# A change to a kernel

A Trainium2 kernel in Tile for eight cores. Each change is traced through the code before it is run; then its result is given, and at the end why.

## The inputs

From the reference program:

~~~python
kernel_name = 'mk_decoder_preln_d1_seqx_r4_18d151'
~~~

The reference program's inputs, by name, type and shape, before any split over the cores:

~~~text
x: bfloat16 [2, 512, 256]
ctx_512: bfloat16 [2, 1024, 128]
L0_attn_Wq: bfloat16 [256, 256]
L0_attn_Wkv: bfloat16 [128, 256]
L0_attn_Wproj: bfloat16 [256, 256]
L0_xattn_Wq: bfloat16 [256, 1024]
L0_xattn_Wk: bfloat16 [128, 1024]
L0_xattn_Wv: bfloat16 [128, 1024]
L0_xattn_Wo: bfloat16 [1024, 256]
L0_xattn_bo: bfloat16 [256]
L0_ffn_gate_weight: bfloat16 [32, 256]
L0_ffn_e_score_correction_bias: bfloat16 [32]
L0_ffn_experts_gate_up: bfloat16 [32, 256, 256]
L0_ffn_experts_down: bfloat16 [32, 256, 128]
L0_ffn_shared_gate_w: bfloat16 [256, 256]
L0_ffn_shared_up_w: bfloat16 [256, 256]
L0_ffn_shared_down_w: bfloat16 [256, 256]
~~~

## The kernel

This version passes the check below.

~~~python
from contextlib import ExitStack
import numpy as np
import ml_dtypes
from concourse import bass, mybir
F32 = mybir.dt.float32
BF = mybir.dt.bfloat16
HF = mybir.dt.float16
FR = mybir.dt.float32r
ACT = mybir.ActivationFunctionType
ALU = mybir.AluOpType
AX = mybir.AxisListType
CORES = ("core_a", "core_b", "hbm")
def input_shard_spec():
    return {
        "x": ("core_a", None, None),
        "ctx_512": ("core_a", None, None),
        "L0_ffn_experts_gate_up": (CORES, None, None),
        "L0_ffn_experts_down": (CORES, None, None),
    }
def _tables():
    p = np.arange(128)
    identity = np.eye(128, dtype=np.float32)
    k, q = p[:, None], p[None, :]
    own = np.where(k <= q, 0.0, -30000.0)
    halo = np.where(k > q, 0.0, -30000.0)
    bf = np.concatenate([identity, own, halo], 1).astype(ml_dtypes.bfloat16)
    theta = 1.0 / 10000.0 ** (np.arange(0, 16, 2, dtype=np.float32) / 16)
    def cs(pos):
        f = np.outer(pos.astype(np.float32), theta)
        return (
            np.concatenate([np.cos(f), np.cos(f)], 1),
            np.concatenate([-np.sin(f), np.sin(f)], 1),
        )
    co, so = cs(p + 128)
    ch, sh = cs(p)
    cos = np.concatenate([np.tile(co, (1, 20)), np.tile(ch, (1, 4))], 1)
    sin = np.concatenate([np.tile(so, (1, 20)), np.tile(sh, (1, 4))], 1)
    hf = np.concatenate([identity, cos, sin], 1).astype(np.float16)
    valid = np.zeros((128, 4), np.float32)
    valid[:, 0] = -30000.0
    return bf, hf, valid
def kernel(tc, ins, outs):
    nc = tc.nc
    out = outs[0]
    bf_np, hf_np, valid_np = _tables()
    bf_dram = nc.inline_tensor(bf_np, name="const_bf")
    hf_dram = nc.inline_tensor(hf_np, name="const_hf")
    valid_dram = nc.inline_tensor(valid_np, name="const_valid")
    PE, DVE, ACTE = mybir.EngineType.PE, mybir.EngineType.DVE, mybir.EngineType.Activation
    def after(later, earlier, why="order"):
        tc.add_manual_dep(
            later.ins, earlier.ins.name, mybir.DependencyInfo(mybir.DependencyClass.NoSync, mybir.DependencyReason.DATA), reason=why
        )
    with (
        tc.sbuf_pool(name="sb", bufs=1) as sb,
        tc.sbuf_pool(name="wk", bufs=3) as wk,
        tc.psum_pool(name="ps", bufs=1) as ps,
        ExitStack() as es,
    ):
        def bank(tag="p", dtype=F32):
            return ps.tile([128, 512 if dtype in (F32, FR) else 1024], dtype, tag=tag, bufs={"p": 2, "t": 1, "acc": 1}[tag], name="bank_" + tag)
        def bank2(dtype=F32):
            return ps.tile([128, 2, 512 if dtype == F32 else 1024], dtype, tag="S", bufs=2, name="bank2")
        order = ExitStack()
        order.enter_context(tc.manual_schedule(engines={PE, DVE, ACTE}))
        onesb = sb.tile([128, 512], BF, name="onesb")
        nc.vector.memset(onesb[:], 1.0)
        zrow = sb.tile([1, 512], HF, name="zrow")
        nc.vector.memset(zrow[:], 0.0)
        pid = nc.vector.partition_id()
        cbf = sb.tile([128, 384], BF, name="cbf")
        nc.sync.dma_start(out=cbf[:, 0:128], in_=bf_dram[:, 0:128])
        def load(name, src, shape, eng, dtype=BF):
            t = sb.tile(shape, dtype, name=name)
            eng.dma_start(out=t[:], in_=src)
            return t
        wqn = load("wqn", ins["L0_attn_Wq"].rearrange("(c p) i -> p c i", p=128), [128, 2, 256], nc.scalar)
        wkvn = load("wkvn", ins["L0_attn_Wkv"][:, :], [128, 256], nc.sync)
        xb = load("xb", ins["x"].rearrange("b (k p) c -> p (b k) c", p=128), [128, 4, 256], nc.scalar)
        chf = sb.tile([128, 896], HF, name="chf")
        idb, ownm, halom = cbf[:, 0:128], cbf[:, 128:256], cbf[:, 256:384]
        idh, cos, sin = chf[:, 0:128], chf[:, 128:512], chf[:, 512:896]
        nc.scalar.dma_start(out=chf[:], in_=hf_dram[:, :])
        nc.sync.dma_start(out=cbf[:, 128:384], in_=bf_dram[:, 128:384])
        hball = load("hball", valid_dram[:, :], [128, 4], nc.sync, F32)
        ctx = load("ctx", ins["ctx_512"].rearrange("b (p c) d -> p (b c) d", p=128), [128, 8, 128], nc.sync)
        gun = load("gun", ins["L0_ffn_experts_gate_up"].rearrange("e (c p) h -> p e c h", p=128), [128, 4, 2, 256], nc.sync)
        dnn = load("dnn", ins["L0_ffn_experts_down"].rearrange("e (c p) i -> p e c i", p=128), [128, 4, 2, 128], nc.sync)
        wpn = load("wpn", ins["L0_attn_Wproj"].rearrange("(c p) i -> p c i", p=128), [128, 2, 256], nc.sync)
        wkn = load("wkn", ins["L0_xattn_Wk"][:, :], [128, 1024], nc.sync)
        wqx = load("wqx", ins["L0_xattn_Wq"].rearrange("(c p) i -> p c i", p=128), [128, 2, 1024], nc.sync)
        sgn = load("sgn", ins["L0_ffn_shared_gate_w"].rearrange("(c p) i -> p c i", p=128), [128, 2, 256], nc.sync)
        sun = load("sun", ins["L0_ffn_shared_up_w"].rearrange("(c p) i -> p c i", p=128), [128, 2, 256], nc.sync)
        sdn = load("sdn", ins["L0_ffn_shared_down_w"].rearrange("(c p) i -> p c i", p=128), [128, 2, 256], nc.sync)
        xoh = sb.tile([128, 2, 256], BF, name="xoh")
        xo, xh = xoh[:, 0, :], xoh[:, 1, :]
        hb = sb.tile([128, 1], F32, name="hb")
        eps = sb.tile([128, 2], F32, name="eps")
        nc.gpsimd.memset(eps[:, 0:1], 1e-5)
        nc.gpsimd.memset(eps[:, 1:2], 1e-18)
        nc.scalar.preload_act_table_set("natural_log_exp_and_others")
        idr = sb.tile([128, 128], FR, name="idr")
        nc.gpsimd.tensor_copy(out=idr[:], in_=idb)
        idr = idr[:]
        qkpad = sb.tile([128, 6, 4, 32], HF, name="qkpad")
        nc.gpsimd.memset(qkpad[:], 0.0)
        vaug = sb.tile([128, 2, 4, 17], HF, name="vaug")
        nc.gpsimd.memset(vaug[:, :, :, 16:17], 1.0)
        v = sb.tile([128, 8, 16, 65], HF, name="v")
        nc.gpsimd.memset(v[:, :, :, 64:65], 1.0)
        wv = load("wv", ins["L0_xattn_Wv"][:, :], [128, 1024], nc.gpsimd, FR)
        bo = load("bo", ins["L0_xattn_bo"][:].unsqueeze(0), [1, 256], nc.gpsimd)
        gwn = load("gwn", ins["L0_ffn_gate_weight"][:, :], [32, 256], nc.gpsimd)
        wo = load("wo", ins["L0_xattn_Wo"].rearrange("(c p) i -> p c i", p=128), [128, 8, 256], nc.gpsimd, FR)
        ebias = load("ebias", ins["L0_ffn_e_score_correction_bias"][:].partition_broadcast(128), [128, 32], nc.gpsimd)
        def cp(dst, src):
            nc.vector.tensor_copy(out=dst, in_=src)
        def acp(dst, src):
            nc.scalar.copy(out=dst, in_=src)
        def transposes(dst, blocks, eng, ident=None, tag="p"):
            pt = bank(tag, {id(idh): HF, id(idr): FR}.get(id(ident), BF))
            ident = idb if ident is None else ident
            n = 0
            for s in blocks:
                w = s.shape[0]
                nc.tensor.transpose(pt[:, n : n + w], s, ident[0:w, 0:w])
                n += w
            if callable(eng):
                eng(dst, pt[:, 0:n])
            else:
                for (e, lo, hi), d in zip(eng, dst):
                    e(d, pt[:, lo:hi])
        ctxT = sb.tile([128, 1024], FR, name="ctxT")
        wkT = sb.tile([128, 8, 128], FR, name="wkT")
        wpT = sb.tile([128, 2, 256], FR, name="wpT")
        mine = sb.tile([128, 4, 768], BF, name="mine")
        oall = sb.tile([128, 8, 256], BF, name="oall")
        every = sb.tile([128, 8, 4 * 768], BF, name="every")
        gwT = sb.tile([128, 2, 32], BF, name="gwT")
        shg = sb.tile([128, 2, 512], BF, name="shg")
        shd = sb.tile([128, 2, 256], BF, name="shd")
        def vunit2(*units):
            b = bank2()
            for j, (kc, half) in enumerate(units):
                nc.tensor.matmul(b[:, j, :], lhsT=ctxT[:, kc * 128 : kc * 128 + 128], rhs=wv[:, half * 512 : half * 512 + 512], start=True, stop=True)
            for j, (kc, half) in enumerate(units):
                acp(v[:, kc, half * 8 : half * 8 + 8, 0:64], b[:, j, :].rearrange("p (h d) -> p h d", d=64))
        def vhalfunit(kc, half, eng, tag="t", behind=None):
            b = bank(tag)
            mm = nc.tensor.matmul(b[:], lhsT=ctxT[:, kc * 128 : kc * 128 + 128], rhs=wv[:, half * 512 : half * 512 + 512], start=True, stop=True)
            if behind is not None:
                after(mm, behind)
            eng(v[:, kc, half * 8 : half * 8 + 8, 0:64], b[:].rearrange("p (h d) -> p h d", d=64))
        def ctx_t(eng, tag):
            transposes(ctxT[:], [ctx[:, c, :] for c in range(8)], eng, tag=tag)
        def mine_gu(e, eng, tag):
            transposes(
                mine[:, e : e + 2, 0:512],
                [gun[:, e + i, f, c * 128 : c * 128 + 128] for i in range(2) for c in range(2) for f in range(2)],
                lambda d, s: eng(d, s.rearrange("p (e f) -> p e f", e=2)),
                tag=tag,
            )
        def mine_dn(eng, tag):
            transposes(
                mine[:, :, 512:768],
                [dnn[:, e, c, :] for e in range(4) for c in range(2)],
                lambda d, s: eng(d, s.rearrange("p (e f) -> p e f", e=4)),
                tag=tag,
            )
        def wk_t(eng, tag):
            transposes(wkT[:].rearrange("p c f -> p (c f)"), [wkn[:, c * 128 : c * 128 + 128] for c in range(8)], eng, tag=tag)
        def wp_t(eng, tag):
            transposes(wpT[:].rearrange("p c f -> p (c f)"), [wpn[:, o, c * 128 : c * 128 + 128] for c in range(2) for o in range(2)], eng, tag=tag)
        def gw_t(eng, tag):
            transposes(gwT[:].rearrange("p c f -> p (c f)"), [gwn[:, c * 128 : c * 128 + 128] for c in range(2)], eng, tag=tag)
        def shg_t(eng, tag):
            transposes(
                shg[:].rearrange("p s f -> p (s f)"), [w[:, s, c * 128 : c * 128 + 128] for s in range(2) for c in range(2) for w in (sgn, sun)], eng, tag=tag
            )
        def shd_t(eng, tag):
            transposes(shd[:].rearrange("p s f -> p (s f)"), [sdn[:, o, s * 128 : s * 128 + 128] for s in range(2) for o in range(2)], eng, tag=tag)
        def stats(src, name):
            n = len(src)
            mv = sb.tile([128, n, 2], F32, name=name + "mv")
            st = sb.tile([128, n, 6], F32, name=name + "st")
            for i in range(n):
                nc.vector.bn_stats(out=st[:, i, :], in_=src[i])
            for i in range(n):
                nc.vector.bn_aggr(out=mv[:, i, :], in_=st[:, i, :])
            return mv
        acc = bank("acc")
        def warm(n):
            for _ in range(n):
                nc.tensor.matmul(acc[:], lhsT=onesb[:, 0:128], rhs=onesb[:], start=True, stop=True)
        warm(6)
        wqkvT = sb.tile([128, 2, 384], BF, name="wqkvT")
        wt = bank("p", BF)
        for c in range(2):
            for i, w in enumerate((wqn[:, 0], wqn[:, 1], wkvn[:])):
                nc.tensor.transpose(wt[:, c * 384 + i * 128 : c * 384 + i * 128 + 128], w[:, c * 128 : c * 128 + 128], idb)
        acp(wqkvT[:].rearrange("p c f -> p (c f)"), wt[:, 0:768])
        blk = pid % 4
        cp(xoh[:, 0:1, :], xb[:, bass.ds(blk, 1), :])
        cp(xoh[:, 1:2, :], xb[:, bass.ds((pid + 3) % 4, 1), :])
        xT0 = sb.tile([128, 2, 2, 128], BF, name="xT0")
        xt = bank("p", BF)
        for i, t in enumerate((xo, xh)):
            for c in range(2):
                nc.tensor.transpose(xt[:, i * 256 + c * 128 : i * 256 + c * 128 + 128], t[:, c * 128 : c * 128 + 128], idb)
        cp(xT0[:].rearrange("p i c t -> p (i c t)"), xt[:, 0:512])
        sums = bank("t")
        for c in range(2):
            nc.tensor.matmul(sums[0:1, 0:256], lhsT=onesb[:, 0:1], rhs=xT0[:, :, c, :], start=c == 0, stop=c == 1)
        mrow = sb.tile([1, 256], HF, name="mrow")
        nc.vector.tensor_scalar(out=mrow[:], in0=sums[0:1, 0:256], scalar1=-1.0 / 256.0, scalar2=None, op0=ALU.mult)
        csum_p = bank("p")
        for c in range(2):
            nc.tensor.matmul(csum_p[0:1, 0:384], lhsT=onesb[:, 0:1], rhs=wqkvT[:, c, :], start=c == 0, stop=c == 1)
        csum = sb.tile([1, 384], HF, name="csum")
        acp(csum[:], csum_p[0:1, 0:384])
        qkv = bank("p")
        parts = ((0, 320, 0, 0), (320, 384, 1, 256), (384, 448, 0, 320), (448, 512, 1, 320))
        nc.tensor.matmul(qkv[:], lhsT=zrow[:, 0:128], rhs=zrow[:], start=True, stop=False)
        for lo, hi, i, w0 in parts:
            for c in range(2):
                nc.tensor.matmul(qkv[:, lo:hi], lhsT=xT0[:, i, c, :], rhs=wqkvT[:, c, w0 : w0 + hi - lo], start=False, stop=False)
        for n, (lo, hi, i, w0) in enumerate(parts):
            nc.tensor.matmul(qkv[:, lo:hi], lhsT=mrow[:, i * 128 : i * 128 + 128], rhs=csum[:, w0 : w0 + hi - lo], start=False, stop=n == 3)
        mv = stats([xo, xh], "l1")
        lnrs = sb.tile([128, 4, 2], F32, name="lnrs")
        nc.scalar.activation(out=lnrs[:, 0, :], in_=mv[:, :, 1], func=ACT.Ln, bias=eps[:, 0:1])
        nc.scalar.activation(out=lnrs[:, 1, :], in_=lnrs[:, 0, :], func=ACT.Exp, scale=0.5)
        nc.scalar.activation(out=lnrs[:, 2, :], in_=lnrs[:, 0, :], func=ACT.Exp, scale=-0.5)
        sd, rs1 = lnrs[:, 1, :], lnrs[:, 2, :]
        epsd = sb.tile([128, 24], F32, name="epsd")
        for lo, hi, b in ((0, 20, 0), (20, 24, 1)):
            nc.vector.tensor_scalar(out=epsd[:, lo:hi], in0=sd[:, b : b + 1].to_broadcast([128, hi - lo]), scalar1=1e-6, scalar2=None, op0=ALU.mult)
        nc.vector.tensor_copy(out=hb[:], in_=hball[:, bass.ds(blk, 1)])
        t1 = sb.tile([128, 24, 16], HF, name="t1")
        t2 = sb.tile([128, 24, 16], HF, name="t2")
        qk3 = sb.tile([128, 24, 16], HF, name="qk3")
        cos3, sin3 = (a.rearrange("p (h d) -> p h d", d=16) for a in (cos, sin))
        sq = sb.tile([128, 384], F32, name="sq")
        nc.scalar.square(out=sq[:], in_=qkv[:, 0:384])
        ss = sb.tile([128, 24], F32, name="ss")
        acp(qk3[:].rearrange("p h d -> p (h d)"), qkv[:, 0:384])
        nc.vector.reduce_sum(out=ss[:], in_=sq[:].rearrange("p (h d) -> p h d", d=16), axis=AX.X)
        nc.scalar.activation(out=ss[:], in_=ss[:], func=ACT.Ln, bias=eps[:, 1:2])
        nc.scalar.activation(out=ss[:], in_=ss[:], func=ACT.Exp, scale=0.5)
        nc.vector.tensor_mul(out=t1[:], in0=qk3[:], in1=cos3)
        nc.vector.tensor_mul(out=t2[:, :, 0:8], in0=qk3[:, :, 8:16], in1=sin3[:, :, 0:8])
        nc.vector.tensor_mul(out=t2[:, :, 8:16], in0=qk3[:, :, 0:8], in1=sin3[:, :, 8:16])
        nc.vector.tensor_add(out=t1[:], in0=t1[:], in1=t2[:])
        nc.vector.tensor_add(out=ss[:], in0=ss[:], in1=epsd[:])
        rn = sb.tile([128, 24], HF, name="rn")
        with nc.allow_low_precision("norms scale fp16 operands"):
            nc.vector.reciprocal(out=rn[:], in_=ss[:])
        nc.vector.tensor_mul(
            out=qkpad[:, 0:4, :, 0:16].rearrange("p r g d -> p g r d"),
            in0=t1[:, 0:16, :].rearrange("p (g r) d -> p g r d", r=4),
            in1=rn[:, 0:16].rearrange("p (g r) -> p g r", r=4).unsqueeze(3).to_broadcast([128, 4, 4, 16]),
        )
        nc.vector.tensor_mul(
            out=qkpad[:, 4:6, :, 0:16].rearrange("p b g d -> p (b g) d"),
            in0=t1[:, 16:24, :],
            in1=rn[:, 16:24].unsqueeze(2).to_broadcast([128, 8, 16]),
        )
        for b in range(2):
            nc.scalar.activation(
                out=vaug[:, b, :, 0:16], in_=qkv[:, 384 + 64 * b : 448 + 64 * b].rearrange("p (g d) -> p g d", d=16), func=ACT.Copy, scale=rs1[:, b : b + 1]
            )
        qkT = sb.tile([128, 768], HF, name="qkT")
        P1 = sb.tile([128, 2, 4, 512], HF, tag="PA", name="P1")
        def mask(s, b):
            m = (ownm, halom)[b].unsqueeze(1).to_broadcast([128, 4, 128])
            for t in s:
                nc.tensor.matmul(t, lhsT=idb, rhs=m, start=True, stop=False)
            return s
        def score1(s, b, gp, whole):
            for j in range(2):
                g = gp * 2 + j
                nc.tensor.matmul(
                    s[j], lhsT=qkT[32 * g : 32 * g + 16, 512 + b * 128 : 640 + b * 128], rhs=qkT[32 * g : 32 * g + 16, 0:512], start=False, stop=True
                )
            for d, t in [(P1[:, b, gp * 2 : gp * 2 + 2, :], whole)] if whole is not None else [(P1[:, b, gp * 2 + j, :], s[j]) for j in range(2)]:
                nc.scalar.activation(out=d, in_=t, func=ACT.Exp, scale=0.25, bias=(0.0 if b == 0 else hb[:, 0:1]))
        def pair():
            w = bank2()
            return [w[:, 0, :], w[:, 1, :]], w[:]
        s0, w0 = pair()
        s1, w1 = pair()
        mask(s0, 0)
        mask(s1, 1)
        ctx_t(acp, "t")
        wk_t(acp, "p")
        warm(3)
        vhalfunit(0, 0, acp, "t")
        transposes(qkT[:], [qkpad[:, j, :, :].rearrange("p g d -> p (g d)") for j in range(6)], cp, idh)
        vhalfunit(1, 0, acp, "p")
        warm(1)
        score1(s0, 0, 0, w0)
        score1(s1, 1, 0, w1)
        vhalfunit(2, 0, cp, "t")
        vhalfunit(3, 0, cp, "p")
        s2, w2 = pair()
        mask(s2, 0)
        score1(s2, 0, 1, w2)
        vhalfunit(4, 0, cp, "t")
        s3, w3 = pair()
        mask(s3, 1)
        score1(s3, 1, 1, w3)
        wp_t(cp, "p")
        l1 = sb.tile([128, 16], F32, name="l1")
        yn = sb.tile([128, 256], FR, name="yn")
        yT = sb.tile([128, 256], FR, name="yT")
        def attend(y, gp, b):
            if b == 0:
                nc.tensor.matmul(y[:, 0:136], lhsT=zrow[:, 0:128], rhs=zrow[:, 0:136], start=True, stop=False)
            for g in (gp * 2, gp * 2 + 1):
                for r in range(4):
                    h = g * 4 + r - gp * 8
                    nc.tensor.matmul(
                        y[:, h * 17 : h * 17 + 17], lhsT=P1[:, b, g, r * 128 : r * 128 + 128], rhs=vaug[:, b, g, :], start=False, stop=b == 1 and h == 7
                    )
        def normalise(gp, y):
            y3 = y[:, 0:136].rearrange("p (h d) -> p h d", d=17)
            nc.vector.reciprocal(out=l1[:, gp * 8 : gp * 8 + 8], in_=y3[:, :, 16])
            nc.vector.tensor_mul(
                out=yn[:, gp * 128 : gp * 128 + 128].rearrange("p (h d) -> p h d", d=16),
                in0=y3[:, :, 0:16],
                in1=l1[:, gp * 8 : gp * 8 + 8].unsqueeze(2).to_broadcast([128, 8, 16]),
            )
            transposes(yT[:, gp * 128 : gp * 128 + 128], [yn[:, gp * 128 : gp * 128 + 128]], cp, idr)
        y0 = bank("p")
        attend(y0, 0, 0)
        attend(y0, 0, 1)
        vhalfunit(5, 0, cp, "t")
        y1 = bank("p")
        attend(y1, 1, 0)
        normalise(0, y0)
        warm(2)
        attend(y1, 1, 1)
        vunit2((6, 0), (7, 0))
        normalise(1, y1)
        vunit2((0, 1), (1, 1))
        pr = bank("p")
        for c in range(2):
            nc.tensor.matmul(pr[:, 0:256], lhsT=yT[:, c * 128 : c * 128 + 128], rhs=wpT[:, c, :], start=c == 0, stop=c == 1)
        warm(2)
        x1 = sb.tile([128, 256], F32, name="x1")
        nc.vector.tensor_add(out=x1[:], in0=pr[:, 0:256], in1=xo)
        mv = stats([x1[:]], "l2")
        mine_gu(0, cp, "t")
        rs = sb.tile([128, 2], F32, name="rs")
        nc.scalar.activation(out=rs[:, 0:1], in_=mv[:, 0, 1:2], func=ACT.Ln, bias=eps[:, 0:1])
        nc.scalar.activation(out=rs[:, 1:2], in_=rs[:, 0:1], func=ACT.Exp, scale=-0.5)
        xn2 = sb.tile([128, 256], HF, name="xn2")
        nc.vector.tensor_scalar(out=xn2[:], in0=x1[:], scalar1=mv[:, 0, 0:1], scalar2=rs[:, 1:2], op0=ALU.subtract, op1=ALU.mult)
        xn2T = sb.tile([128, 256], HF, name="xn2T")
        warm(2)
        transposes(xn2T[:], [xn2[:, c * 128 : c * 128 + 128] for c in range(2)], cp, idh)
        qT = sb.tile([128, 8, 128], FR, name="qT")
        qx = sb.tile([128, 16, 128], FR, name="qx")
        def query(hp0, n, e):
            b = bank("p")
            for i in range(n):
                hp = hp0 + i
                for c in range(2):
                    nc.tensor.matmul(
                        b[:, i * 128 : i * 128 + 128], lhsT=wqx[:, c, hp * 128 : hp * 128 + 128], rhs=xn2T[:, c * 128 : c * 128 + 128], start=c == 0, stop=c == 1
                    )
            e(qT[:, hp0 : hp0 + n, :].rearrange("p h t -> p (h t)"), b[:, 0 : n * 128])
        query(0, 2, cp)
        vunit2((2, 1), (3, 1))
        P2 = [sb.tile([128, 8, 4, 128], HF, tag="PB" if i == 0 else "PA", name=f"P2_{i}") for i in range(2)]
        o2 = sb.tile([128, 16, 64], FR, name="o2")
        oT = sb.tile([128, 8, 128], FR, name="oT")
        l2 = sb.tile([128, 16], F32, name="l2")
        def absorb(G, odd, e, tag):
            b = bank(tag)
            for i in range(2):
                hp = G * 2 + i
                nc.tensor.matmul(
                    b[:, i * 128 : i * 128 + 128], lhsT=wkT[64 * odd : 64 * odd + 64, hp, :], rhs=qT[64 * odd : 64 * odd + 64, hp, :], start=True, stop=True
                )
            e(qx[:, G * 4 + odd * 2 : G * 4 + odd * 2 + 2, :].rearrange("p h t -> p (h t)"), b[:, 0:256])
        slots = (0, 2, 1, 3)
        def scores(G, j):
            s = bank2()
            for i in range(2):
                k0 = (j * 2 + i) * 128
                nc.tensor.matmul(
                    s[:, i, :], lhsT=ctxT[:, k0 : k0 + 128], rhs=qx[:, G * 4 : G * 4 + 4, :].rearrange("p h t -> p (h t)"), start=True, stop=True
                )
            return nc.scalar.activation(
                out=P2[G % 2][:, 2 * j : 2 * j + 2].rearrange("p k h t -> p k (h t)"), in_=s[:], func=ACT.Exp, scale=0.125, bias=0.0
            )
        def pv(G, b, j):
            if j == 0:
                nc.tensor.matmul(b[:, 0:260], lhsT=zrow[:, 0:128], rhs=zrow[:, 0:260], start=True, stop=False)
            for kc in (2 * j, 2 * j + 1):
                for h in range(4):
                    p = P2[G % 2][:, kc, slots.index(h), :]
                    nc.tensor.matmul(b[:, h * 65 : h * 65 + 65], lhsT=p, rhs=v[:, kc, G * 4 + h, :], start=False, stop=kc == 7 and h == 3)
        def finish_norm(G, b):
            p3 = b[:, 0:260].rearrange("p (h d) -> p h d", d=65)
            nc.vector.reciprocal(out=l2[:, G * 4 : G * 4 + 4], in_=p3[:, :, 64])
            nc.vector.tensor_mul(
                out=o2[:, G * 4 : G * 4 + 4, :], in0=p3[:, :, 0:64], in1=l2[:, G * 4 : G * 4 + 4].unsqueeze(2).to_broadcast([128, 4, 64])
            )
        def finish_turn(G):
            transposes(
                oT[:, G * 2 : G * 2 + 2, :].rearrange("p h t -> p (h t)"),
                [o2[:, 2 * hp : 2 * hp + 2, :].rearrange("p h d -> p (h d)") for hp in (G * 2, G * 2 + 1)],
                cp,
                idr,
                tag="t",
            )
        def finish_out(G):
            if G == 0:
                nc.tensor.matmul(acc[:, 0:256], lhsT=onesb[0:1, 0:128], rhs=bo[:], start=True, stop=False)
            for hp in (G * 2, G * 2 + 1):
                nc.tensor.matmul(acc[:, 0:256], lhsT=oT[:, hp, :], rhs=wo[:, hp, :], start=False, stop=hp == 7)
        absorb(0, 0, cp, "p")
        absorb(0, 1, acp, "t")
        query(2, 4, cp)
        vunit2((4, 1), (5, 1))
        query(6, 2, acp)
        mine_gu(2, cp, "t")
        pb = [None] * 4
        turns = {0: (1, 0), 1: (1, 1), 3: (2, 0), 4: (2, 1), 7: (3, 0), 8: (3, 1)}
        for n in range(16):
            G, j = divmod(n, 4)
            scores(G, j)
            if n == 0:
                vhalfunit(6, 1, cp, "p")
            if n >= 2:
                g, jj = divmod(n - 2, 4)
                if jj == 0:
                    pb[g] = bank("p")
                pv(g, pb[g], jj)
                if jj == 3:
                    finish_norm(g, pb[g])
            if n >= 6 and n % 4 == 2:
                finish_turn(n // 4 - 1)
            if n >= 7 and n % 4 == 3:
                finish_out(n // 4 - 1)
            if n in turns:
                absorb(*turns[n], cp, "t")
            if n == 1:
                mine_dn(cp, "t")
                cc = es.enter_context(tc.collective(replica_groups=[list(range(8))], shared_outs=[every[:], oall[:]], sems=2))
                inc = cc.remote_dma_broadcast_einops(every[:], mine[:].rearrange("p e f -> p (e f)"), remote_sem=cc.sems[0], repeat="R p f -> S p R f")
                cc.wait_inc(cc.sems[0], inc, acquire=[every[:]])
            if n == 2:
                vhalfunit(7, 1, cp, "t")
        pv(3, pb[3], 2)
        pv(3, pb[3], 3)
        finish_norm(3, pb[3])
        finish_turn(3)
        finish_out(3)
        order.close()
        gw_t(acp, "t")
        shg_t(acp, "t")
        shd_t(acp, "t")
        x2 = sb.tile([128, 256], F32, name="x2")
        nc.vector.tensor_add(out=x2[:], in0=acc[:, 0:256], in1=x1[:])
        mv = stats([x2[:]], "l3")
        nc.scalar.activation(out=rs[:, 0:1], in_=mv[:, 0, 1:2], func=ACT.Ln, bias=eps[:, 0:1])
        nc.scalar.activation(out=rs[:, 1:2], in_=rs[:, 0:1], func=ACT.Exp, scale=-0.5)
        dummy = sb.tile([128, 1], F32, name="dummy")
        nc.scalar.activation(out=dummy[:], in_=rs[:, 1:2], func=ACT.Silu)
        rs = rs[:, 1:2]
        xhl = sb.tile([128, 2, 256], HF, name="xhl")
        xf = sb.tile([128, 256], F32, name="xf")
        for d in (xhl[:, 0, :], xf[:]):
            nc.vector.tensor_scalar(out=d, in0=x2[:], scalar1=mv[:, 0, 0:1], scalar2=rs[:, 0:1], op0=ALU.subtract, op1=ALU.mult)
        nc.vector.tensor_sub(out=xhl[:, 1, :], in0=xf[:], in1=xhl[:, 0, :])
        xT = sb.tile([128, 2, 2, 128], HF, name="xT")
        for i in range(2):
            transposes(xT[:, i].rearrange("p c t -> p (c t)"), [xhl[:, i, c * 128 : c * 128 + 128] for c in range(2)], cp, idh)
        lg = bank()
        for n in range(4):
            nc.tensor.matmul(lg[:, 0:32], lhsT=xT[:, n // 2, n % 2, :], rhs=gwT[:, n % 2, :], start=n == 0, stop=n == 3)
        sc = sb.tile([128, 32], F32, name="sc")
        nc.scalar.activation(out=sc[:], in_=lg[:, 0:32], func=ACT.Tanh, scale=0.5)
        nc.vector.tensor_scalar(out=sc[:], in0=sc[:], scalar1=0.5, scalar2=0.5, op0=ALU.mult, op1=ALU.add)
        sfc = sb.tile([128, 32], F32, name="sfc")
        nc.vector.tensor_add(out=sfc[:], in0=sc[:], in1=ebias[:])
        gs = sb.tile([128, 8], F32, name="gs")
        nc.vector.reduce_max(out=gs[:], in_=sfc[:].rearrange("p (g e) -> p g e", e=4), axis=AX.X)
        top = sb.tile([128, 2, 8], F32, name="top")
        nc.vector.max(out=top[:, 0, :], in_=gs[:])
        nc.vector.tensor_scalar(out=gs[:], in0=gs[:], scalar1=top[:, 0, 3:4], scalar2=None, op0=ALU.is_ge)
        nc.vector.tensor_mul(
            out=sfc[:].rearrange("p (g e) -> p g e", e=4),
            in0=sfc[:].rearrange("p (g e) -> p g e", e=4),
            in1=gs[:].unsqueeze(2).to_broadcast([128, 8, 4]),
        )
        nc.vector.max(out=top[:, 1, :], in_=sfc[:])
        cw = sb.tile([128, 32], F32, name="cw")
        wsum = sb.tile([128, 1], F32, name="wsum")
        nc.vector.scalar_tensor_tensor(out=cw[:], in0=sfc[:], scalar=top[:, 1, 5:6], in1=sc[:], op0=ALU.is_ge, op1=ALU.mult, accum_out=wsum[:])
        nc.vector.tensor_scalar(out=wsum[:], in0=wsum[:], scalar1=1e-20, scalar2=0.4, op0=ALU.add, op1=ALU.mult)
        nc.vector.reciprocal(out=wsum[:], in_=wsum[:])
        ch = sb.tile([128, 32], HF, name="ch")
        gate_last = nc.vector.tensor_scalar(out=ch[:], in0=cw[:], scalar1=wsum[:, 0:1], scalar2=None, op0=ALU.mult)
        acc = bank("acc")
        ne = 34
        for e0 in range(0, ne, 4):
            n = min(4, ne - e0)
            gu = bank2()
            for i in range(n):
                e = e0 + i
                w = every[:, e // 4, (e % 4) * 768 : (e % 4) * 768 + 512] if e < 32 else shg[:, e - 32, :]
                for f in range(2):
                    for c in range(2):
                        nc.tensor.matmul(
                            gu[:, f, i * 128 : i * 128 + 128], lhsT=w[:, c * 256 + f * 128 : c * 256 + f * 128 + 128], rhs=xT[:, 0, c, :], start=c == 0, stop=c == 1
                        )
            sg = wk.tile([128, 512], HF, name="sg")
            nc.scalar.activation(out=sg[:, 0 : n * 128], in_=gu[:, 0, 0 : n * 128], func=ACT.Silu)
            hm = wk.tile([128, 512], HF, name="hm")
            if e0 < 12:
                us = wk.tile([128, 512], HF, name="us")
                nc.scalar.copy(out=us[:], in_=gu[:, 1, :])
                um = nc.vector.tensor_mul(out=hm[:], in0=us[:], in1=sg[:])
            else:
                um = nc.vector.tensor_mul(out=hm[:, 0 : n * 128], in0=gu[:, 1, 0 : n * 128], in1=sg[:, 0 : n * 128])
            after(um, gate_last)
            if e0 < 32:
                cbp = bank()
                for i in range(n):
                    nc.tensor.matmul(cbp[:, i * 128 : i * 128 + 128], lhsT=ch[:, e0 + i : e0 + i + 1].to_broadcast([128, 128]), rhs=idh, start=True, stop=True)
                cb = wk.tile([128, 512], HF, name="cb")
                nc.scalar.copy(out=cb[:], in_=cbp[:])
                hc = wk.tile([128, 512], HF, name="hc")
                nc.vector.tensor_mul(out=hc[:], in0=hm[:], in1=cb[:])
            else:
                hc = hm
            for i in range(n):
                e = e0 + i
                w = every[:, e // 4, (e % 4) * 768 + 512 : (e % 4) * 768 + 768] if e < 32 else shd[:, e - 32, :]
                nc.tensor.matmul(acc[:, 0:256], lhsT=hc[:, i * 128 : i * 128 + 128], rhs=w, start=e == 0, stop=e == ne - 1)
        o = sb.tile([128, 256], BF, name="o")
        nc.vector.tensor_add(out=o[:], in0=acc[:, 0:256], in1=x2[:])
        inc = cc.remote_dma_broadcast_einops(oall[:], o[:], remote_sem=cc.sems[1], repeat="R p f -> S p R f")
        cc.wait_inc(cc.sems[1], inc, acquire=[oall[:]])
        es.pop_all().close()
        nc.sync.dma_start(out=out.rearrange("b t c -> (b t) c").rearrange("(r p) c -> p r c", p=128), in_=oall[:])
~~~

## The check

Each version is built for the chip and then run in the instruction-level simulator with its race detector on. The run must end, and the outputs must be finite and agree with the reference within bounds. A version can fail by a data race, a semaphore race, a deadlock, NaN or inf, wrong values, a read of memory that it has not written, or a refusal by the build. The simulator fills memory that was never written with NaN and refuses most reads of bytes that still belong to an earlier tile. Tile gives a tile its slot at its first write; tiles of one tag take their slots in the order in which the code first writes them, while other ready work may be reordered; a deadlock over slots is found when the kernel is built. The race detector takes semaphore waits and drains, with what follows from them, as order. Queue order serves between TensorE's matmuls and transposes, except in the row-tile case below; on another engine it does not order a compute instruction's write after an earlier compute instruction's read, whatever the distance. It also counts as data races, when nothing orders them, two engines on one PSUM bank and 32-partition quadrant, reads included; two matmuls from different row tiles of one tiling mode into one bank and quadrant; and two Pool instructions in which different Q7 cores both read or both write the same 16 partitions, the cores being counted from each operand's start partition. A wait on an engine's compute instruction covers its earlier compute instructions. Most reads of SBUF or PSUM bytes last written under another tensor's name are refused, padding included.

## Change 1, to the kernel above

~~~diff
--- before.py
+++ after.py
@@ -292,12 +292,11 @@
         mask(s0, 0)
         mask(s1, 1)
         ctx_t(acp, "t")
-        wk_t(acp, "p")
-        warm(3)
+        warm(4)
         vhalfunit(0, 0, acp, "t")
         transposes(qkT[:], [qkpad[:, j, :, :].rearrange("p g d -> p (g d)") for j in range(6)], cp, idh)
         vhalfunit(1, 0, acp, "p")
-        warm(1)
+        warm(2)
         score1(s0, 0, 0, w0)
         score1(s1, 1, 0, w1)
         vhalfunit(2, 0, cp, "t")
@@ -342,7 +341,7 @@
         attend(y1, 1, 1)
         vunit2((6, 0), (7, 0))
         normalise(1, y1)
-        vunit2((0, 1), (1, 1))
+        wk_t(acp, "t")
         pr = bank("p")
         for c in range(2):
             nc.tensor.matmul(pr[:, 0:256], lhsT=yT[:, c * 128 : c * 128 + 128], rhs=wpT[:, c, :], start=c == 0, stop=c == 1)
~~~

### Trace

1. The diff, in order.
   - Hunk 1 removes `wk_t(acp, "p")` (eight transposes of `wkn` into a bf16 bank of tag "p", copied to `wkT`) and raises `warm(3)` to `warm(4)`. The warm matmuls write `acc`.
   - Hunk 1 also raises `warm(1)` to `warm(2)` after `vhalfunit(1, 0, acp, "p")`.
   - Hunk 2 replaces `vunit2((0, 1), (1, 1))` by `wk_t(acp, "t")`. One tag "S" tile and two ACT copies into `v` go; one tag "t" tile and one ACT copy into `wkT` come.

2. The extra warm matmuls. `nc.tensor.matmul(acc[:], lhsT=onesb[:, 0:128], rhs=onesb[:], start=True, stop=True)` runs twice more. Does anything depend on what `acc` holds then? The first real use is `finish_out(0)`, which opens with `start=True` over columns 0:256. The Trainium skill (PSUM) says such a matmul clears the bank's bits and overwrites, so leftovers do not enter. All of these writes are on TensorE and full-height. This place closes.

3. The moved `wkT`. Who writes it before its first read? The first reader is `absorb(0, 0, cp, "p")`, with `lhsT=wkT[64 * odd : 64 * odd + 64, hp, :]`. In the code `wk_t` now stands before `pr`, and `absorb(0, 0, ...)` comes after `query(0, 2, cp)` and `vunit2((2, 1), (3, 1))`. The one ACT copy fills all 1024 columns. The read is by TensorE and depends on that copy as a data edge, for which Tile sets the semaphore. The move is sound.

4. Does the tag "t" slot hold? The dtype is BF, so the tile is 1024 × 2 B = 2048 B, one bank. The eight transposes put 128 columns each at 0, 128, ..., 896: even runs from aligned starts. The previous "t" tile is that of `vhalfunit(5, 0, cp, "t")`, whose DVE copy precedes in the code; the next is `mine_gu(0, cp, "t")`. On PE the order is the vhalfunit matmul, later the wk transposes, then the mine transposes; each waits only for a copy that depends on earlier PE work. No cycle arises.

5. Tags "p" and "S". Removing one "p" tile leaves `vhalfunit(1, 0)`, the qkT transposes, `vhalfunit(3, 0)`, `wp_t`, `y0`, `y1`, and so on, over two slots. At `normalise(0, y0)` the slot wanted is that of `y0`, whose last reader is the DVE multiply just before; `y1` keeps the other. With "S" there is one tile fewer between `vunit2((6, 0), (7, 0))` and `vunit2((2, 1), (3, 1))`, each freed by its own ACT copies. PSUM stays at p 2 + t 1 + acc 1 + S 4 = 8 banks.

6. The removed `vunit2((0, 1), (1, 1))`. Its copies were `acp(v[:, kc, half * 8 : half * 8 + 8, 0:64], ...)`, that is `v[:, 0, 8:16, 0:64]` and `v[:, 1, 8:16, 0:64]`. Is that pair written anywhere else? The remaining calls are: half 0 for kc 0, 1, 2, 3, 4, 5 by `vhalfunit`, and 6, 7 by `vunit2`; half 1 for kc 2, 3 and 4, 5 by `vunit2`, and 6 and 7 by `vhalfunit` at n = 0 and n = 2. That is 14 of the 16 (kc, half) units; (0, 1) and (1, 1) are missing. The only other writer is `nc.gpsimd.memset(v[:, :, :, 64:65], 1.0)`, which covers column 64 alone.

7. Is the missing part read? `pv` takes `rhs=v[:, kc, G * 4 + h, :]` with all 65 columns.
   - n = 2: g = 0, jj = 0, kc 0 and 1, heads 0 to 3: written.
   - n = 6: g = 1, heads 4 to 7: written.
   - n = 10: g = 2, jj = 0, kc 0 and 1, heads 8 to 11: columns 0:64 were never written.
   - n = 14: g = 3, heads 12 to 15, the same.

   `v` has its own name in a pool with `bufs=1`, so no earlier tile's finite data fills those bytes; they are the NaN of unwritten memory. The matmul would carry NaN into `pb[2]`, `o2`, `acc`, `x2` and the output, unless the read itself is stopped first.

8. Weighing. The warm matmuls, the moved `wkT` and the slot changes close. The dropped value units for key chunks 0 and 1, heads 8 to 15, are a fault on every schedule, since no instruction writes them. The first event is the TensorE read of `v[:, 0, 8, 0:64]` in `pv(2, pb[2], 0)`; NaN downstream is its consequence. The forecast is failure as a read of never-written memory, with NaN as the neighbouring label.

Verdict before the run: it reads memory that it has not written, or goes out of bounds (chance of passing: 2 in 100).

### Result

The version read memory that it had not written, or went out of bounds.

~~~text
concourse.bass_interp.WorkerFailure: Worker process crashed during simulation: 1 (exit code 1), 2 (exit code 1), 3 (exit code 1), 4 (exit code 1), 5 (exit code 1), 6 (exit code 1), 7 (exit code 1), 8 (exit code 1)
Worker 1 raised RuntimeError: Attempt to read data for sbuf tensor v_154 (id: 29) accessed memory that's partially uninitialized
(The other workers' errors are in this exception's `raised`, and on stderr.)
~~~

## Trying a fix

Steps 6 to 8 already found this fault. The message names `v_154`, the tile `v`, as partially uninitialized: `v[:, 0:2, 8:16, 0:64]` lost its only writer with `vunit2((0, 1), (1, 1))`, and `pv(2, pb[2], 0)` is its first reader.

~~~diff
--- before.py
+++ after.py
@@ -343,4 +343,5 @@
         normalise(1, y1)
         wk_t(acp, "t")
+        vunit2((0, 1), (1, 1))
         pr = bank("p")
         for c in range(2):
~~~

All 16 (kc, half) units are written again, each before its first `pv`. `wk_t` keeps its new place and the warm matmuls stay. The tag "S" sequence is that of the passing kernel, and PSUM remains at 8 banks. The added ACT copies follow the `wkT` copy and depend only on earlier PE work, so no cycle is seen. A second fault hidden in the slot order is a small risk. Chance of passing: 95 in 100.

The patched version passed the check.

The run confirms that restoring `vunit2((0, 1), (1, 1))` cures the fault: all 16 units are written before their reads. The moved `wk_t` and both raised warm counts stay. The patch gives up the removal of the "S" tile at that place. The units could also go later, before `pv(2, pb[2], 0)`; the patched version was not run on a chip.

## Why change 1 failed

The deciding rule is the check's: a version can fail by a read of memory that it has not written, and this one did. Before the change, `vunit2((0, 1), (1, 1))` protected these reads by filling the two units. The message names only the tensor, so `pv(2, pb[2], 0)` as the exact instruction is likely.

A chip would be harmed too: the value products for context rows of chunks 0 and 1, heads 8 to 15, are never computed, so `pv` would use whatever bytes lie there. Not run on a chip.

The trace in hindsight. The forecast was right. Step 6 decided it by counting the (kc, half) calls: 8 of half 0 and 6 of half 1, 14 in all. Step 7 placed the first bad read at n = 10. Both recount correctly.

The result settles the open choice between a refused read and NaN downstream: the read itself was stopped. The patched version keeps the moved `wk_t(acp, "t")` and the extra warm matmuls, which agrees with steps 2 to 4 and with what step 5 says of tag "p". It puts the dropped "S" tile back, so it does not test step 5 on one "S" tile fewer. Step 5 lists two "p" tiles in the wrong order: the qkT transposes come before `vhalfunit(1, 0, acp, "p")` in the code. In step 2, "full-height" holds for the output partitions only: the opening matmul of `finish_out(0)` has `lhsT=onesb[0:1, 0:128]` and contracts a single row. Neither point changes the forecast.

To carry over. When a change removes or replaces a call that fills part of a larger tile, list every remaining call by its indices and compare the set with what the later loop reads. Here 14 of 16 (kc, half) units remained, and a memset of the ones column did not cover the rest.
